# A change to a kernel

A Trainium2 kernel in raw Bass. Each change is traced through the code before it is run; then its result is given, and at the end why.

## The inputs

From the reference program:

~~~python
kernel_name = 'mk_gps_d2_gnn_r8_21a7ee'
~~~

The reference program's inputs, by name, type and shape:

~~~text
x: float32 [1250, 512]
src: int32 [20000]
dst: int32 [20000]
edge_attr_8: float32 [20000, 8]
L0_gnn_ln_g: float32 [512]
L0_gnn_ln_b: float32 [512]
L0_gnn_Wq: float32 [512, 512]
L0_gnn_bq: float32 [512]
L0_gnn_Wk: float32 [512, 512]
L0_gnn_bk: float32 [512]
L0_gnn_Wv: float32 [512, 512]
L0_gnn_bv: float32 [512]
L0_gnn_W1: float32 [512, 512]
L0_gnn_b1: float32 [512]
L0_gnn_W2: float32 [512, 512]
L0_gnn_b2: float32 [512]
L0_mix_Wqkv: float32 [1536, 512]
L0_mix_Wout: float32 [512, 512]
L0_mix_bout: float32 [512]
L0_ffn_Wg: float32 [512, 8]
L0_ffn_bg: float32 [8]
L0_ffn_W1: float32 [8, 512, 256]
L0_ffn_b1: float32 [8, 256]
L0_ffn_W2: float32 [8, 256, 512]
L0_ffn_b2: float32 [8, 512]
L1_gnn_W1l: float32 [512, 512]
L1_gnn_b1l: float32 [512]
L1_gnn_W1r: float32 [512, 512]
L1_gnn_W2l: float32 [512, 512]
L1_gnn_b2l: float32 [512]
L1_gnn_W2r: float32 [512, 512]
L1_gnn_ln1_w: float32 [512]
L1_gnn_ln1_b: float32 [512]
L1_gnn_ln2_w: float32 [512]
L1_gnn_ln2_b: float32 [512]
L1_mix_Wq: float32 [512, 512]
L1_mix_Wk: float32 [512, 512]
L1_mix_Wv: float32 [512, 512]
L1_mix_Wo: float32 [512, 512]
L1_mix_bo: float32 [512]
L1_mix_proj: float32 [266, 64]
L1_ffn_Wg: float32 [512, 16]
L1_ffn_bg: float32 [16]
L1_ffn_We: float32 [16, 512, 512]
L1_ffn_be: float32 [16, 512]
~~~

## The kernel

This version passes the check below. Parts that the changes do not touch are left out, as marked.

~~~python
from collections import namedtuple
from contextlib import ExitStack
import concourse.bass as bass
from concourse import mybir
import numpy as np
P = 128
N = 1250
D = 512
E = 20000
H = 8
HD = D // H
NT = 10
NP = NT * P
LAST = N - (NT - 1) * P
KC = D // P
GRP = [(0, 4), (4, 4), (8, 2)]
CH = [(0, 512), (512, 512), (1024, 256)]
# ... lines 18 to 25 left out
M = 266
# ... lines 27 to 62 left out
    return c, np.broadcast_to(np.arange(NP, dtype=np.float16), (P, NP)).copy()
class Build:
# ... lines 65 to 67 left out
    def over(self, name, new, shape, dt=F32, words=0):
        return self.nc.alloc_sbuf_tensor_at(f"s{self.stage}_{new}", shape, dt, offset=self.where[name] + 4 * words)
    def tools(self, ctx, sems):
        nc = self.nc
        self.stage = n = self.stage + 1
        def sb(name, shape, dt=F32):
            self.where[name] = -(-nc.sbuf_base // 32) * 32
            return ctx.enter_context(nc.sbuf_tensor(f"s{n}_{name}", shape, dt))
        ps = lambda name, shape, dt=F32: ctx.enter_context(nc.psum_tensor(f"s{n}_{name}", shape, dt))
# ... lines 77 to 84 left out
    def semaphore(self, name):
        self.held.append(self.nc.alloc_semaphore(name))
        return self.held[-1]
# ... lines 88 to 97 left out
    def take(self):
        n, k = self.n, len(self.banks)
        self.n += 1
        if n >= k:
            self.pe.wait_ge(self.free, n - k + 1)
        return self.banks[n % k]
    def done(self, ins):
        ins.then_inc(self.full, 1)
# ... lines 106 to 108 left out
    def take(self):
        self.n += 1
        self.eng.wait_ge(self.full, self.n)
        return self.banks[(self.n - 1) % len(self.banks)]
    def done(self, ins):
        ins.then_inc(self.free, 1)
    def all_done(self):
        self.eng.wait_ge(self.free, self.n)
def product(nc, dst, lhs, rhs, first=True, last=True):
    for i, (x, y) in enumerate(zip(lhs, rhs)):
        ins = nc.tensor.matmul(dst, x, y, start=first and i == 0, stop=last and i == len(lhs) - 1)
    return ins
def product3(nc, dst, lh, ll, rh, rl):
    return product(nc, dst, lh + ll + lh, rh + rh + rl)
def tile(x, t):
    return [x[:, c, t * P:(t + 1) * P] for c in range(x.shape[1])]
def chunks(w, c0=0, cw=D):
    return [w[:, c, c0:c0 + cw] for c in range(w.shape[1])]
def transposes(nc, fill, rows, ident, t0, nt, c):
    dst = fill.take()
    for t in range(nt):
        last = nc.tensor.transpose(dst[:, t * P:(t + 1) * P], rows[:, t0 + t, c * P:(c + 1) * P], ident)
# ... lines 131 to 176 left out
        return self.nc.scalar.activation(out, rows, ACT.Identity, scale=self.ln[:, n % 4, 2:3], bias=self.ln[:, n % 4, 3:4])
def row_chunks(w):
    return w.rearrange("(c p) n -> p c n", p=P)
def bcast(v, parts=P):
    return v.rearrange("(a n) -> a n", a=1).broadcast_to([parts, v.shape[0]])
def prepare(b, top):
# ... lines 183 to 192 left out
    b.xnT = psb("xnT", [P, KC, NP])
# ... lines 194 to 199 left out
    ident = cst[:, 0:128]
# ... lines 201 to 208 left out
    with ExitStack() as ctx:
        sb, ps, s = b.tools(ctx, "cst_in iota_in x_in ids_in ew_in gb_in zeroed stats roots root2 scaled xn tp tp_free onehot "
                                "chain_v counted offs_ps based pairs mm mm_free ids rec_ready pad_ready zero_in "
                                "pad_out kv_sb consts lnb")
        w_in = [b.semaphore(f"w_in{i}") for i in range(2)]
# ... lines 214 to 217 left out
        xn = xn_reg[:, :].rearrange("p (t d) -> p t d", t=NT)
# ... lines 219 to 233 left out
        before = sb("before", [EP, EP], BF16)
# ... lines 235 to 300 left out
            def take():
                n[0] += 1
                act.wait_ge(s.tp, n[0])
                return bank[(n[0] - 1) % 4]
# ... lines 305 to 442 left out
        def _(pe):
            n, m = [0], [0]
            def take():
                n[0] += 1
                if n[0] > 4:
                    pe.wait_ge(s.tp_free, n[0] - 4)
                return bank[(n[0] - 1) % 4]
            def fill():
# ... lines 451 to 508 left out
def linear_attention(b, top):
    nc, a, cst = b.nc, b.a, b.cst
    ident = cst[:, 0:128]
    with ExitStack() as ctx:
        sb, ps, s = b.tools(ctx, "fa fa_free fd fd_free kmax kexp qsub qexp qn v_in krow qT_in ctx_in cv ca "
                                "dst_oh dst_ps dst_sb deg_out deg_in degmax q_in")
        w_in = [b.semaphore(f"mw_in{i}") for i in range(3)]
        sb("w_reg", [P, 3 * KC * D])
# ... lines 517 to 567 left out
        def _(pe):
# ... lines 569 to 583 left out
            def rows(dst, wi, t, sem):
# ... lines 585 to 736 left out
def edge_scores(b, top):
# ... lines 738 to 747 left out
    b.mid = top.enter_context(ExitStack())
# ... lines 749 to 754 left out
    with ExitStack() as ctx:
        sb, ps, s = b.tools(ctx, "loaded loaded1 qh ql identb zeroed ids idsT dist away ohT qe prod red wv_in vs vs_free v_sb")
# ... lines 757 to 766 left out
        wv = b.over("AT", "wv", [P, KC, D], F32, KC * NP)
# ... lines 768 to 806 left out
        def _(act):
# ... lines 808 to 815 left out
            for j in range(NT):
                nc.scalar.activation(qh[:, j, :], q_rows[:, j, :], ACT.Copy).then_inc(s.qh, 1)
            act.wait_ge(s.zeroed, 1)
            for k, n in ((0, P), (1, TILES - P)):
                act.wait_ge(s.ids, k + 1)
                nc.scalar.activation(idsT[k][0:n, :], psD[k][0:n, 0:P], ACT.Copy).then_inc(s.idsT, 1)
# ... lines 822 to 824 left out
        def _(dve):
# ... lines 826 to 828 left out
            for j in range(NT):
                dve.wait_ge(s.qh, j + 1)
                nc.vector.tensor_tensor(ql[:, j, :], q_rows[:, j, :], qh[:, j, :], ALU.subtract).then_inc(s.ql, 1)
# ... lines 832 to 835 left out
            def values(k):
                dve.wait_ge(s.vs, k + 1)
                if k == 0:
                    dve.wait_ge(s.wv_in, 32)
# ... lines 840 to 863 left out
        def _(pe):
# ... lines 865 to 880 left out
            for v in range(QUADS):
# ... lines 882 to 884 left out
                for i in quad(v):
# ... lines 886 to 894 left out
                    if (t - V_FROM) % V_EVERY == 0 and 0 <= k <= NT:
                        if k == 0 and c == 0:
                            pe.wait_ge(s.wv_in, 32)
# ... lines 898 to 903 left out
def edge_softmax(b, top):
    nc, cst = b.nc, b.cst
    G = ST // 16
    with ExitStack() as ctx:
        sb, ps, s = b.tools(ctx, "c srep_s tpw tps evac ends sel selc carried squared minus back spread tb fin less fw fw_free row1")
# ... lines 909 to 913 left out
        T = sb("T", [P, G, P])
        M = [sb(f"M{q}", [P, G, P]) for q in range(2)]
# ... lines 916 to 926 left out
        ident = cst[:, 0:128]
# ... lines 928 to 936 left out
        def _(dve):
# ... lines 938 to 984 left out
            def subtract(n):
                g0, g1 = third(n)
                dve.wait_ge(s.fin, n + 1)
                v.tensor_tensor(by_group(g0, g1), Wg[:, g0:g1, :, :].rearrange("p g h t -> p t (g h)"),
                                bank[3 + n][:, 0:(g1 - g0) * P].rearrange("p (x t) -> p t x", t=16), ALU.subtract).then_inc(s.less, 1)
# ... lines 990 to 1035 left out
        def _(act):
            for which, dst in ((0, flat(Ft)), (1, Wt)):
                for n in range(3):
                    w = (min(4 * n + 4, G) - 4 * n) * P
                    act.wait_ge(s.tps, 3 * which + n + 1)
                    nc.scalar.activation(dst[:, 4 * n * P:4 * n * P + w], bank[3 * which + n][:, 0:w], ACT.Copy).then_inc(s.evac, 1)
# ... lines 1042 to 1047 left out
            nc.scalar.activation(Y[:, 2:4, :].rearrange("h q (t g) -> h q t g", t=16),
                                 bank[1][:H, 0:16 * 2 * G].rearrange("h (t q g) -> h q t g", t=16, q=2), ACT.Copy).then_inc(s.carried, 1)
            for q, e in ((0, 0), (1, P - 1)):
# ... lines 1051 to 1054 left out
                nc.scalar.activation(M[q][:, :, :], M[q][:, :, :], ACT.Copy, scale=-BIG).then_inc(s.minus, 1)
# ... lines 1056 to 1064 left out
def edge_sums(b, top):
    nc = b.nc
    with ExitStack() as ctx:
        sb, ps, s = b.tools(ctx, "zeroed made0 made1 oh0 oh1 used ready kept counts rounded stored split cv")
        VB = 8
        arrived = [b.semaphore(f"v_in{i}") for i in range(VB)]
# ... lines 1071 to 1080 left out
        acc = ps("acc", [P, 2, 4, D])
# ... lines 1082 to 1100 left out
        def _(dve):
            link = chain(dve, s.cv)
            nc.vector.memset(zeros[:, :], 0.0).then_inc(s.zeroed, 1)
            def split(k):
# ... lines 1105 to 1108 left out
                nc.vector.tensor_tensor(W3[:, part, 2 * H:3 * H], rest[:, part, :], W3[:, part, H:2 * H],
                                        ALU.subtract).then_inc(s.split, 1)
# ... lines 1111 to 1138 left out
        def _(act):
# ... lines 1140 to 1146 left out
            for j in range(NT):
# ... lines 1148 to 1156 left out
                for out, src in ((b.vals[:, j, :], pV), (b.den[:, j, :], pA[:, 2, 256:256 + 3 * H])):
                    nc.scalar.activation(out, src, ACT.Copy).then_inc(s.kept, 1)
                for k, (c0, cw) in enumerate(CH):
                    nc.scalar.activation(A32[j % 2][:, c0:c0 + cw], pA[:, k, 0:cw], ACT.Copy).then_inc(s.counts, 1)
# ... lines 1161 to 1165 left out
                nc.scalar.activation(b.AT[:, j, :], A32[j % 2][:, :], ACT.Copy).then_inc(s.rounded, 1)
            act.wait_ge(s.kept, 2 * NT)
            act.wait_ge(s.rounded, NT)
    b.mid.close()
# ... lines 1170 to 1175 left out
def block_in(nc, b, k, out, x_in):
    nc.gpsimd.indirect_dma_start(out=out, out_offset=None, in_=b.x_rows,
                                 in_offset=bass.IndirectOffsetOnAxis(ap=b.rows[:, k:k + 1], axis=0)).then_inc(x_in[k % 4], 16)
def attention_out(b, top):
    nc, a, cst = b.nc, b.a, b.cst
    ident = cst[:, 0:128]
# ... lines 1182 to 1184 left out
    b.rows = b.over("den", "rows", [P, BLOCKS], I32, 128)
    b.experts = b.over("den", "experts", [P, 4], I32, 160)
    b.b1 = psb("b1", [P, EXP0, HID0])
    b.x_rows = nc.dram_tensor("x_rows", (NP, D), F32).ap()
    b.wall_in = b.semaphore("wall_in")
    with ExitStack() as ctx:
        sb, ps, s = b.tools(ctx, "fa fa_free fd fd_free fv fv_half fv_free lg lg_free pf pf_free b_in listed routed g_in normed biased stats sd scaled xf cv cp "
                                "consts expd shifted sums hot inv rows stored kept w12h w12l woh wol wo_used mixh mixl vTl")
        EARLY = 4
        wo_in = [b.semaphore(f"wo_in{c}") for c in range(KC)]
        w12h, woh = (b.over("wall", n, [P, KC, D], F32R, (EARLY + i) * 4 * D) for i, n in enumerate(("w12h", "woh")))
# ... lines 1196 to 1201 stand in the diff
        b.wr = [b.over("b12", "wr_first", [P, D])[:, :]] + [wr_in[:, i, :] for i in range(3)]
        bias = b.over("wr_in", "bias", [P, 2, D])
        mixh, mixl = b.over("wr_in", "mixh", [P, KC, P], F32R, D), b.over("xnT", "mixl", [P, KC, NP], F32R)
        rden = b.over("wr_in", "rden", [P, NT, H], F32, 2 * D)
        wg, bg = sb("wg", [P, KC, EXP0]), sb("bg", [P, EXP0])
        place, both = sb("place", [P, EXP0]), sb("both", [P, NT, EXP0], BF16)
        lgs, top8, chosen = b.over("wr_in", "lgs", [P, NT, EXP0], F32, 2 * D + 80), sb("top8", [P, NT, 8]), sb("chosen", [P, 2])
        ix8, two, mp = sb("ix8", [P, 8], U32), b.over("wr_in", "two", [P, NT, 2, EXP0], F32, 2 * D + 160), sb("mp", [P, 2, EXP0])
# ... lines 1210 to 1213 left out
        lower, all1 = (b.over("wr_in", n, [P, P], BF16, o) for n, o in (("lower", 2 * D + 320), ("all1", 2 * D + 384)))
# ... lines 1215 to 1230 left out
        XB, YB = 4, 3
        x_in = [b.semaphore(f"x_in{i}") for i in range(XB)]
        y_out = [b.semaphore(f"y_out{i}") for i in range(YB)]
        over = lambda name, shape, words: b.over("xnT", name, shape, F32, words)
# ... lines 1235 to 1238 left out
        hT = [over(f"hT{i}", [P, 2, P], 7 * D + i * HID0) for i in range(2)]
# ... lines 1240 to 1248 left out
        def _(sp):
            sp.dma_start(bias[:, 0, :], bcast(a["L0_gnn_b2"])).then_inc(s.b_in, 16)
            sp.dma_start(bias[:, 1, :], bcast(a["L0_mix_bout"])).then_inc(s.b_in, 16)
# ... lines 1252 to 1259 left out
            for t in range(NT):
                if t == NT - 1:
                    sp.wait_ge(s.fd, NT)
                    for e in range(EARLY, EXP0):
                        expert_in(sp, b, e)
                sp.wait_ge(s.xf, t + 1)
                sp.dma_start(b.x_rows[t * P:(t + 1) * P, :], vals[:, t, :]).then_inc(s.kept if t < 6 else s.stored, 16)
            for k in range(BLOCKS):
                sp.wait_ge(z.ysb, k + 1)
                sp.dma_start(y_slots[k * P:(k + 1) * P, :], y[k % YB][:, :]).then_inc(y_out[k % YB], 16)
                if k == 2:
                    sp.wait_ge(s.routed, 1)
                    sp.dma_start(b.wl[:, :, :], row_chunks(a["L1_gnn_W1lT"])).then_inc(z.wl_in, 16)
                    for c in range(KC):
                        sp.dma_start(b.wr[c], a["L1_gnn_W1rT"][c * P:(c + 1) * P, :]).then_inc(z.wl_in, 16)
# ... lines 1275 to 1278 left out
        def _(pool):
            link = chain(pool, s.cp)
            pool.wait_ge(s.b_in, 32)
            link(nc.gpsimd.tensor_tensor(bias[:, 0, :], bias[:, 0, :], bias[:, 1, :], ALU.add))
            link(nc.gpsimd.tensor_tensor(bias[:, 0, :], bias[:, 0, :], b.b12[:, :], ALU.add))
            def mixed(t):
# ... lines 1285 to 1289 left out
                nc.gpsimd.tensor_tensor(mixl[:, :, t * P:(t + 1) * P], x, mixh[:, :, :], ALU.subtract).then_inc(s.mixl, 1)
# ... lines 1291 to 1299 left out
            pool.wait_ge(s.rows, 1)
# ... lines 1301 to 1306 left out
        def _(dve):
# ... lines 1308 to 1319 left out
            for c in range(KC):
                dve.wait_ge(s.w12h, c + 1)
                v.tensor_tensor(w12l[:, c, :], b.w12[:, c, :], w12h[:, c, :], ALU.subtract).then_inc(s.w12l, 1)
# ... lines 1323 to 1329 left out
            def low(t):
                src = turned_v.take()
                if t >= 2:
                    dve.wait_ge(s.fd, t - 1)
# ... lines 1334 to 1337 left out
            for c in range(KC):
                dve.wait_ge(s.woh, c + 1)
                v.tensor_tensor(wol[:, c, :], wo[:, c, :], woh[:, c, :], ALU.subtract).then_inc(s.wol, 1)
# ... lines 1341 to 1441 left out
            v.tensor_copy(b.rows[:, :], lgb[0][:, 0:BLOCKS]).then_inc(s.rows, 1)
# ... lines 1443 to 1446 left out
            v.tensor_tensor(lgs[:, :, :], lgs[:, :, :], top8[:, :, 0:1].broadcast_to([P, NT, EXP0]), ALU.subtract).then_inc(s.shifted, 1)
# ... lines 1448 to 1478 left out
        def _(act):
            turned_v = Emptier(act, bank[0:2], s.fv, s.fv_half)
            full = Emptier(act, bank[2:3], s.fa, s.fa_free)
            def high(t):
                src = turned_v.take()
                if t >= 2:
                    act.wait_ge(s.fd, t - 1)
                turned_v.done(nc.scalar.activation(vTh[t % 2][:, :, :], src[:, :].rearrange("p (c n) -> p c n", c=KC), ACT.Copy))
            for c in range(KC):
                nc.scalar.activation(w12h[:, c, :], b.w12[:, c, :], ACT.Copy).then_inc(s.w12h, 1)
            high(0)
            high(1)
            for c in range(KC):
                act.wait_ge(wo_in[c], 16)
                nc.scalar.activation(woh[:, c, :], wo[:, c, :], ACT.Copy).then_inc(s.woh, 1)
            for t in range(NT + 1):
                if t:
                    norm.apply(act, vals[:, t - 1, :], R0[:, t - 1, :], t - 1).then_inc(s.xf, 1)
# ... lines 1497 to 1506 left out
            def turned_x(k):
# ... lines 1508 to 1510 left out
                nc.scalar.activation(xT[k % 2][:, :, :], xTb[k % 2][:, :].rearrange("p (c n) -> p c n", c=KC), ACT.Copy).then_inc(z.xts, 1)
# ... lines 1512 to 1516 left out
            def turned_h(k):
# ... lines 1518 to 1520 left out
                nc.scalar.activation(hT[k % 2][:, :, :], hTb[k % 2][:, 0:HID0].rearrange("p (c n) -> p c n", c=2), ACT.Copy).then_inc(z.hts, 1)
# ... lines 1522 to 1531 left out
        def _(pe):
            fv = Filler(pe, bank[0:2], s.fv, s.fv_free)
            fa = Filler(pe, bank[2:3], s.fa, s.fa_free)
            fd = Filler(pe, bank[3:5], s.fd, s.fd_free)
            def turn(fill, t):
                dst = fill.take()
                for c in range(KC):
                    last = nc.tensor.transpose(dst[:, c * P:(c + 1) * P], vals[:, t, c * P:(c + 1) * P], ident)
                fill.done(last)
            def logits(t):
                pe.wait_ge(s.fa_free, t + 1)
                if t >= 2:
                    pe.wait_ge(s.lg_free, t - 1)
                product(nc, lgb[t % 2][:, 0:EXP0], tile(mixT, t), chunks(wg, 0, EXP0)).then_inc(s.lg, 1)
# ... lines 1546 to 1558 left out
            for t in range(NT + 2):
# ... lines 1560 to 1565 left out
                if t < NT:
                    dst = fd.take()
                    pe.wait_ge(s.mixl, t + 1)
                    xh, xl = chunks(mixh, 0, P), tile(mixl, t)
                    product(nc, dst[:, :], xh + xl + xh, chunks(woh) * 2 + chunks(wol), last=False).then_inc(s.wo_used, 1)
                    pe.wait_ge(s.fv_free, t + 1)
                    xh, xl = chunks(vTh[t % 2], 0, P), chunks(vTl[t % 2], 0, P)
# ... lines 1573 to 1576 left out
                if 1 <= t <= NT:
                    pe.wait_ge(s.xf, t)
# ... lines 1579 to 1596 left out
            def turn_x(k):
                pe.wait_ge(x_in[k % XB], 16 * (k // XB + 1))
# ... lines 1599 to 1613 left out
            def turn_h(k):
# ... lines 1615 to 1617 left out
                for m in range(2):
                    last = nc.tensor.transpose(hTb[k % 2][:, m * P:(m + 1) * P], h[k % 2][:, m * P:(m + 1) * P], ident)
                last.then_inc(z.ht, 1)
            def second(k):
# ... lines 1622 to 1624 left out
                for m in range(2):
                    last = nc.tensor.matmul(secb[k % 2][:, :], hT[k % 2][:, m, :],
# ... lines 1627 to 1637 left out
                if k + 2 < BLOCKS:
                    turn_x(k + 2)
                second(k)
            for r in regs:
                pe.free_register(r)
    b.route.close()
    b.fold.close()
def sage(b, top):
    nc, a, cst = b.nc, b.a, b.cst
# ... lines 1647 to 1659 stand in the diff
        R0, xn, xnT, AT = b.R0, b.vals, b.xnT, b.AT
        GB = 4
        g_in = [b.semaphore(f"g_in{i}") for i in range(GB)]
        yg = [h[:, 6 + i, :] for i in range(GB)]
        E3 = 3 * EXP0
        b2 = b.over("y_lo", "b2", [E3, D], F32, 6 * D)
        combT = b.over("y_lo", "combT", [E3, NP], F32R, 7 * D)
        comb3 = b.over("y_lo", "comb3", [P, NT, E3], F32R, 7 * D + NP)
        b2_hi, b2_parts = b.over("y_hi", "b2_hi", [E3, D], F32R, 8 * D), b.over("y_hi", "b2_parts", [E3, D], F32R, 9 * D)
        third = sb("third", [E3, 1])
        T = [P, KC, NP]
# ... lines 1671 to 1676 stand in the diff
        LEFT = NT * (H * VW - D)
        wkl = b.wkl = b.over("y_lo", "wkl", [P, KC, D], F32R, LEFT)
        b.where_xh, b.where_v32 = b.where["h"], b.where["y_hi"]
        b.where_wkl, b.where_wkh = b.where["y_lo"] + 4 * LEFT, b.where["y_lo"] + 4 * (LEFT + H * M)
        wkh = b.wkh = b.over("y_lo", "wkh", [P, KC, D], F32R, LEFT + H * M)
        A32 = b.over("AT", "A32", [P, NT, NP])
        VEC = (("L1_gnn_b1l", "L1_gnn_ln1_w", "L1_gnn_ln1_b"), ("L1_gnn_b2l", "L1_gnn_ln2_w", "L1_gnn_ln2_b"))
        block = ctx.enter_context(nc.Block())
        @block.sync
        def _(sp):
            for i in range(3):
                sp.dma_start(b2[i * EXP0:(i + 1) * EXP0, :], a["L0_ffn_b2"]).then_inc(s.b2_in, 16)
            few = sp.value_load(b.few[0:1, 0:1], min_val=0, max_val=1)
            with sp.If(few == 0):
                sp.dma_start(A32[:, :, :], b.AT_dram).then_inc(s.at_in, 16)
            for i in range(2):
                if i:
                    sp.wait_ge(s.z_in, NT)
                    sp.dma_start(wl[:, :, :], row_chunks(a["L1_gnn_W2lT"])).then_inc(s.w_in, 16)
                    for c in range(KC):
                        sp.dma_start(wr[c], a["L1_gnn_W2rT"][c * P:(c + 1) * P, :]).then_inc(s.w_in, 16)
                else:
                    sp.wait_ge(s.acc, 4)
                sp.dma_start(vec[:, 0, :], bcast(a[VEC[i][0]])).then_inc(s.b_in, 16)
                if i:
# ... lines 1702 to 1708 stand in the diff
        @block.tensor
        def _(pe):
            fa = Filler(pe, bank[:2], s.fa, s.fa_free)
            fy = Filler(pe, bank[2:4], s.fy, s.fy_free)
            fd = Filler(pe, bank[4:6], s.fd, s.fd_free)
            few = pe.value_load(b.few[0:1, 0:1], min_val=0, max_val=1)
            for n, (t0, nt) in enumerate(GRP):
                pe.wait_ge(s.c24, 3)
                if n == 2:
                    pe.wait_ge(s.cbs, 1)
                for t in range(nt):
                    last = nc.tensor.transpose(bank[6 + n % 2][:E3, t * P:(t + 1) * P], comb3[:, t0 + t, :].bitcast(F32), ident)
                last.then_inc(s.cbt, 1)
            pe.wait_ge(s.cbs, 3)
            pe.wait_ge(s.b_st, 1)
            def expert_bias(t):
                if t >= 2:
                    pe.wait_ge(s.bbs, t - 1)
# ... lines 1727 to 1757 stand in the diff
                        for t in range(NT):
# ... lines 1759 to 1764 stand in the diff
            for t in range(NT):
                dst = fv.take()
                fv.done(product3(nc, dst[:, :], tile(xh, t), tile(xl, t), chunks(wvh), chunks(wvl)))
        @block.scalar
        def _(act):
# ... lines 1770 to 1783 stand in the diff
            act.wait_ge(s.b2_in, 48)
            nc.scalar.activation(b2_hi[:, :], b2[:, :], ACT.Copy).then_inc(s.b_hi, 1)
            for n, (t0, nt) in enumerate(GRP):
                act.wait_ge(s.cbt, n + 1)
                nc.scalar.activation(combT[:, t0 * P:(t0 + nt) * P], bank[6 + n % 2][:E3, 0:nt * P], ACT.Copy).then_inc(s.cbs, 1)
            for t in range(NT + 2):
                if t < NT:
                    norm.root(act, t)
                    norm.apply(act, xn[:, t, :], R0[:, t, :], t).then_inc(s.xn, 1)
                    rows_in(0, t)
                if t >= 2:
# ... lines 1795 to 1816 stand in the diff
                fv.done(nc.scalar.activation(v32[:, t, :, 0:HD], src[:, :].rearrange("p (h d) -> p h d", h=H), ACT.Copy))
                if t == 1:
                    act.wait_ge(s.wk_in, 16)
                if t in (1, 2):
                    for c in range(2 * t - 2, 2 * t):
                        nc.scalar.activation(wkh[:, c, :], wk[:, c, :], ACT.Copy).then_inc(s.wkh, 1)
        @block.vector
        def _(dve):
            v = nc.vector
            link = chain(dve, s.cv)
            fy = Emptier(dve, bank[2:4], s.fy_half, s.fy_free)
            fd = Emptier(dve, bank[4:6], s.fd, s.fd_free)
            v.tensor_copy(comb3[:, :, 0:EXP0], b.comb[:, :, :]).then_inc(s.c24, 1)
            dve.wait_ge(s.c24, 1)
            v.tensor_tensor(comb3[:, :, EXP0:2 * EXP0], b.comb[:, :, :], comb3[:, :, 0:EXP0], ALU.subtract).then_inc(s.c24, 1)
            v.tensor_copy(comb3[:, :, 2 * EXP0:E3], comb3[:, :, 0:EXP0]).then_inc(s.c24, 1)
            link(v.tensor_scalar(third[:, :], cst[:E3, 603:604], 2.0 * EXP0, -1.0, ALU.is_ge, ALU.mult))
            link(v.tensor_scalar(rdeg[:, :], b.deg[:, :], 1.0, None, ALU.max))
            link(v.reciprocal(rdeg[:, :], rdeg[:, :]))
# ... lines 1836 to 1841 stand in the diff
                if t == 0:
                    dve.wait_ge(s.b_in, 16 * (layer + 1))
                src = fd.take()
                fd.done(v.tensor_tensor((h, xn)[layer][:, t, :], src[:, :], vec[:, 0, :], ALU.add))
                dve.wait_ge(s.fd_free, fd.n)
                dve.sem_inc(s.z_in, 1)
            def expert_sums(t):
                for k in range(2):
                    n = 2 * t + k
                    dve.wait_ge(g_in[n % GB], 16 * (n // GB + 1))
                    if k:
                        dve.wait_ge(s.acc, n)
                    v.scalar_tensor_tensor(out=R0[:, t, :], in0=yg[n % GB], scalar=b.best[:, t, k:k + 1], in1=R0[:, t, :],
                                           op0=ALU.mult, op1=ALU.add).then_inc(s.acc, 1)
                dve.wait_ge(s.acc, 2 * t + 2)
                dve.wait_ge(s.bb, t + 1)
                v.tensor_tensor(R0[:, t, :], R0[:, t, :], bank[6 + t % 2][:, :], ALU.add).then_inc(s.bbs, 1)
                dve.wait_ge(s.bbs, t + 1)
            for t in range(NT + 2):
                if t < NT:
                    expert_sums(t)
                    norm.stats(dve, link, R0[:, t, :], t)
                    norm.scales(dve, link, t)
                if t >= 2:
                    y_low_and_z(0, t - 2)
            for layer, out in ((0, h), (1, xn)):
# ... lines 1868 to 1873 stand in the diff
                        src = fd.take()
                        fd.done(v.scalar_tensor_tensor(out=out[:, t, :], in0=src[:, :], scalar=rdeg[:, t:t + 1], in1=out[:, t, :],
                                                       op0=ALU.mult, op1=ALU.add))
                        fd.all_done()
# ... lines 1878 to 1890 stand in the diff
                    if t >= 3 and layer == 0:
# ... lines 1892 to 1908 stand in the diff
                    if t < NT:
                        pool.wait_ge(s.hw, layer * NT + t + 1)
                        nc.gpsimd.tensor_tensor(out[:, t, :], out[:, t, :], vec[:, 2, :], ALU.add).then_inc(s.hb, 1)
                    if t:
                        u = t - 1
                        pool.wait_ge((s.h1, s.hb)[layer], layer * NT + u + 1)
# ... lines 1915 to 1920 stand in the diff
    EPS = 1e-4
    NORM = float(HD) ** -0.25
    VW = HD + 1
    with ExitStack() as ctx:
        sb, ps, s = b.tools(ctx, "w_in whs wls p_in p_zero ones_in bo biased cv "
                                "fs fs_free fk fk_free sqs sq_used dg_free qin "
                                "km km_free gm gx gx_free kbias ek ek_free ekb ctx_in ct ct_free kb_ps kb_in "
                                "dq dq_free kmx qbias rden scaled tq tq_free used oq_half oq_free fo fo_free o_in scr "
                                "g_in stats sd normed xf tr tr_free sums mean lgp idx sc ex gate gp xhi xlo weh wel be_in fe fe_free y out_s")
        T = [P, KC, NP]
        kf = b.over("AT", "kf", T, F32)
        wst = b.over("AT", "wst", [P, KC, D], F32, 2 * KC * NP)
# ... lines 1933 to 1935 left out
        sb("gap", [P, 8 * D - (H + 6) * M - 4])
        sb("xh_reg", [P, KC * NP])
        sb("v_reg", [P, NT * H * VW])
        xh, xl, v32 = b.xh, b.xl, b.v32
# ... lines 1940 to 1942 left out
        heads_of = lambda x, cw, i: x[:cw, 12 * i:12 * i + 12, :].rearrange("p (q b) d -> p q b d", b=3)[:, :, 0:3:2, :]
        placed = lambda x, cw, i, h: x[:cw, 12 * i + 3 * (h // 2) + h % 2:12 * i + 3 * (h // 2) + h % 2 + 2, :].rearrange("p b d -> p (b d)")
# ... lines 1945 to 1947 left out
        WH = [b.wkh, b.over("E0", "WqH", [P, KC, D], F32R), b.over("E1", "WoH", [P, KC, D], F32R)]
        WL = [b.wkl, b.over("E1", "WqL", [P, KC, D], F32R), b.over("cT", "WoL", [P, KC, D], F32R)]
# ... lines 1950 to 1957 left out
        bo = b.over("AT", "bo", [P, D], F32, 2 * KC * NP + KC * D)
        we_in = [b.semaphore(f"we_in{c}") for c in range(KC)]
        wg, bg, be = sb("wg", [P, KC, EXP1]), sb("bg", [1, EXP1]), sb("be", [P, D])
# ... lines 1961 to 1964 left out
        xf, xfT = b.over("AT", "xf", [P, NT, D]), b.over("AT", "xfT", T, F32, KC * NP)
# ... lines 1966 to 1974 left out
        def _(sp):
# ... lines 1976 to 1979 left out
            for i in range(2):
                if i:
                    sp.wait_ge(s.wls, i)
                sp.dma_start(wst[:, :, :], row_chunks(a[W[i]])).then_inc(s.w_in, 16)
# ... lines 1984 to 1999 left out
        def _(pool):
            g = nc.gpsimd
            g.memset(pj[:, :, :], 0.0).then_inc(s.p_zero, 1)
            def split(i):
                pool.wait_ge(s.w_in, 16 * (i + 1))
                g.tensor_copy(WH[i + 1][:, :, :], wst[:, :, :]).then_inc(s.whs, 1)
                pool.wait_ge(s.whs, i + 1)
                g.tensor_tensor(WL[i + 1][:, :, :], wst[:, :, :], WH[i + 1][:, :, :], ALU.subtract).then_inc(s.wls, 1)
# ... lines 2008 to 2027 left out
        def _(pe):
# ... lines 2029 to 2141 left out
            for t in range(NT + 2):
# ... lines 2143 to 2145 left out
                if t >= 2:
                    pe.wait_ge(s.xf, t - 1)
# ... lines 2148 to 2153 left out
            product(nc, bank[6][0:1, 0:EXP1], [mean[:, c:c + 1] for c in range(KC)], chunks(wg, 0, EXP1)).then_inc(s.lgp, 1)
# ... lines 2155 to 2158 left out
            for t in range(NT):
                dst = fe.take()
                cols = slice(t * P, (t + 1) * P)
                pe.wait_ge(s.xlo, t + 1)
# ... lines 2163 to 2169 left out
        def _(act):
            f = nc.scalar.activation
            fs = Emptier(act, bank[0:4], s.fs, s.fs_free)
            def transposed(nsq):
                for k in range(KC * len(CH)):
# ... lines 2175 to 2178 left out
                    f(sq[k % 2][:, 0:cw], src[:, 0:cw], ACT.Square, scale=NORM).then_inc(s.sqs, 1)
# ... lines 2180 to 2183 left out
            for r in range(2):
# ... lines 2185 to 2192 left out
                for h in range(4):
                    f(cT[:VW, 4 * r + h, :], bank[4 + h][:VW, 0:M], ACT.Copy).then_inc(s.ctx_in, 1)
# ... lines 2195 to 2205 left out
            for k in range(len(GH) + 3):
# ... lines 2207 to 2214 left out
                if k >= 3:
                    t0, nt, h = GH[k - 3]
                    if h % 2:
                        act.wait_ge(s.used, 2 * NT + k - 2)
                        f(xh[:, h // 2, t0 * P:(t0 + nt) * P], bank[6 + ((k - 3) // 2) % 2][:, 0:nt * P], ACT.Copy).then_inc(s.oq_half, 1)
# ... lines 2220 to 2227 left out
            for t in range(NT + 3):
                if t < NT:
                    norm.root(act, t)
                if 1 <= t <= NT:
                    norm.apply(act, xf[:, t - 1, :], R0[:, t - 1, :], t - 1).then_inc(s.xf, 1)
# ... lines 2233 to 2242 left out
            for t in range(NT):
                f(fh[:, :, t * P:(t + 1) * P], xfT[:, :, t * P:(t + 1) * P], ACT.Copy).then_inc(s.xhi, 1)
            act.wait_ge(s.sc, 1)
            f(sc[:, 2, :], sc[:, 1, :], ACT.Exp).then_inc(s.ex, 1)
            for c in range(KC):
                act.wait_ge(we_in[c], 16)
                f(weh[:, c, :], wes[:, c, :], ACT.Copy).then_inc(s.weh, 1)
        @block.vector
        def _(dve):
# ... lines 2252 to 2258 left out
            def half_norms(i):
                dve.wait_ge(s.sq_used, i * KC * len(CH))
# ... lines 2261 to 2279 left out
            v.tensor_scalar(kb[:, :, :], diag[:, 0, :, :], -1.0, g1[:, 1:2], ALU.mult, ALU.subtract).then_inc(s.kbias, 1)
# ... lines 2281 to 2291 left out
            for k in range(len(GH) + 3):
# ... lines 2293 to 2303 left out
                if k < len(GH):
                    t0, nt, h = GH[k]
                    for t in range(t0, t0 + nt):
# ... lines 2307 to 2310 left out
                        v.tensor_tensor(qb[:, t, h:h + 1], qmax[:, t, h:h + 1], diag[:, 1, t, h:h + 1], ALU.subtract).then_inc(s.qbias, 1)
# ... lines 2312 to 2387 left out
~~~

## The check

Each version is built for the chip and then run in the instruction-level simulator with its race detector on. The run must end, and the outputs must be finite and agree with the reference within bounds. A version can fail by a data race, a semaphore race, a deadlock, NaN or inf, wrong values, a read of memory that it has not written, or a refusal by the build. The simulator fills memory that was never written with NaN and refuses most reads of bytes that still belong to an earlier tile.

## Change 1, to the kernel above

~~~diff
--- before.py
+++ after.py
@@ -1196,6 +1196,7 @@
         wo, wol = (b.over("wall", n, [P, KC, D], dt, (EARLY + 2) * 4 * D) for n, dt in (("wo", F32), ("wol", F32R)))
         w12l = b.over("w12", "w12l", [P, KC, D], F32R)
         vTh, vTl = ([b.over("wall", f"{n}{i}", [P, KC, P], F32R, 7 * 4 * D + (2 * k + i) * D) for i in range(2)] for k, n in enumerate(("vTh", "vTl")))
+        sb("gap", [P, 112])
         sb("wr_in", [P, 3 * D])
         b.wl = b.over("w12", "wl", [P, KC, D])
         wr_in = b.over("wr_in", "wr_rest", [P, 3, D])
@@ -1647,13 +1648,19 @@
     ident = cst[:, 0:128]
     with ExitStack() as ctx:
         sb, ps, s = b.tools(ctx, "fa fa_free fy fy_half fy_free fd fd_free stats sd scaled xn z_in hn hw hb h1 cv  "
-                                "mid at_in w_in b_in lnv_in x3a wv_in wk_in xh xl wvh wvl wkh wkl fv fv_free b2_in c24 cbt cbs b_hi b_st bb bbs acc")
+                                "mid at_in w_in b_in lnv_in x3a wv_in wk_in whi wll wrl xf xlo x_out x_in xh xl wvh wvl wkh wkl fv fv_free b2_in c24 cbt cbs b_hi b_st bb bbs acc")
         sb("w_reg", [P, 5 * D])
         wl, wr = b.wl, b.wr
         vec = sb("vec", [P, 3, D])
         h = sb("h", [P, NT, D])
         y_hi, y_lo = sb("y_hi", [P, NT, D], F32R), sb("y_lo", [P, NT, D], F32R)
-        hT = [sb(f"hT{i}", [P, KC, P]) for i in range(2)]
+        xhi = [sb(f"xhi{i}", [P, KC, P], F32R) for i in range(2)]
+        xlo = [b.over("xnT", f"xlo{i}", [P, KC, P], F32R, (8 + i) * D) for i in range(2)]
+        wlh, wrh = (b.over("xnT", n, [P, KC, D], F32R, k * KC * D) for k, n in enumerate(("wlh", "wrh")))
+        wll = b.over("w_reg", "wll", [P, KC, D], F32R)
+        wr_low = b.over("wr_in", "wr_low", [P, 3, D], F32R)
+        wrl = [b.over("w_reg", "wrl_first", [P, D], F32R, KC * D)[:, :]] + [wr_low[:, i, :] for i in range(3)]
+        xT_dram = nc.dram_tensor("xT_dram", (P, KC, NP), F32).ap()
         rdeg = sb("rdeg", [P, NT])
         norm = RowNorm(nc, sb, "n", s.stats, s.sd, s.scaled)
         bank = [ps(f"bank{i}", [P, D]) for i in range(8)]
@@ -1671,6 +1678,7 @@
         xh, xl = b.xh, b.xl = b.over("h", "xh", T, F32R), b.over("xnT", "xl", T, F32R)
         wv, wvl = b.over("w_reg", "wv", [P, KC, D]), b.over("w_reg", "wvl", [P, KC, D], F32R)
         wvh = sb("wvh", [P, KC, D], F32R)
+        xf = b.over("wvh", "xf", [P, KC, P])
         wk = b.over("AT", "wk", [P, KC, D], F32, 2 * KC * NP)
         VW = HD + 1
         v32 = b.v32 = b.over("y_hi", "v32", [P, NT, H, VW])
@@ -1702,7 +1710,15 @@
                     sp.wait_ge(s.h1, NT)
                 for j in (1, 2):
                     sp.dma_start(vec[:, j, :], bcast(a[VEC[i][j]])).then_inc(s.lnv_in, 16)
+                if i == 0:
+                    for t in range(NT):
+                        sp.wait_ge(s.xf, t + 1)
+                        sp.dma_start(xT_dram[:, :, t * P:(t + 1) * P], xf[:, :, :]).then_inc(s.x_out, 16)
+            sp.wait_ge(s.x_out, 16 * NT)
             sp.wait_ge(s.fd, 3 * NT)
+            sp.wait_ge(s.xlo, 2 * NT)
+            for c0, cw in CH:
+                sp.dma_start(xnT[:, :, c0:c0 + cw], xT_dram[:, :, c0:c0 + cw]).then_inc(s.x_in, 16)
             sp.dma_start(wv[:, :, :], row_chunks(a["L1_mix_Wv"])).then_inc(s.wv_in, 16)
             sp.wait_ge(s.fd, 4 * NT)
             sp.dma_start(wk[:, :, :], row_chunks(a["L1_mix_Wk"])).then_inc(s.wk_in, 16)
@@ -1727,31 +1743,34 @@
                 nc.tensor.matmul(bank[6 + t % 2][:, :], combT[:, t * P:(t + 1) * P], b2_parts[:, :], start=True, stop=True).then_inc(s.bb, 1)
             expert_bias(0)
             expert_bias(1)
-            for layer, rows in ((0, xn), (1, h)):
-                for t in range(NT + 1):
-                    if layer and t == 1:
-                        pe.wait_ge(s.w_in, 16 * (KC + 1))
-                    if t:
-                        u = t - 1
-                        pe.wait_ge(s.fa_free, layer * NT + u + 1)
-                        x = tile(xnT, u) if layer == 0 else [hT[u % 2][:, c, :] for c in range(KC)]
-                        dst = fy.take()
-                        fy.done(product(nc, dst[:, :], x, chunks(wl)))
-                    if t < NT:
-                        pe.wait_ge((s.xn, s.h1)[layer], t + 1)
-                        dst = fa.take()
-                        for c in range(KC):
-                            last = nc.tensor.transpose(dst[:, c * P:(c + 1) * P], rows[:, t, c * P:(c + 1) * P], ident)
-                        fa.done(last)
-                        if layer == 0 and t + 2 < NT:
-                            expert_bias(t + 2)
-                    if t:
-                        dst = fd.take()
-                        fd.done(product(nc, dst[:, :], x, wr))
+            def turn(layer, t):
+                pe.wait_ge((s.xn, s.h1)[layer], t + 1)
+                dst = fa.take()
+                for c in range(KC):
+                    last = nc.tensor.transpose(dst[:, c * P:(c + 1) * P], (xn, h)[layer][:, t, c * P:(c + 1) * P], ident)
+                fa.done(last)
+                if layer == 0 and t + 2 < NT:
+                    expert_bias(t + 2)
+            def parts(fill, layer, t, high, low):
+                pe.wait_ge(s.fa_free, layer * NT + t + 1)
+                pe.wait_ge(s.xlo, layer * NT + t + 1)
+                dst = fill.take()
+                fill.done(product3(nc, dst[:, :], chunks(xhi[t % 2], 0, P), chunks(xlo[t % 2], 0, P), high, low))
+            turn(0, 0)
+            for layer in range(2):
+                for t in range(NT):
+                    if t and t + 1 < NT:
+                        turn(layer, t + 1)
+                    pe.wait_ge(s.wll, KC * (layer + 1))
+                    parts(fy, layer, t, chunks(wlh), chunks(wll))
+                    if t == 0 and layer == 0:
+                        turn(0, 1)
+                    pe.wait_ge(s.wrl, KC * (layer + 1))
+                    parts(fd, layer, t, chunks(wrh), wrl)
                 pe.wait_ge(s.fy_free, NT * (layer + 1))
-                n = fd.n
+                n, m = fd.n, fa.n
                 for yes, A, dt in ((1, AT, F32R), (0, A32, F32)):
-                    fd.n = n
+                    fd.n, fa.n = n, m
                     with pe.If(few == yes):
                         if not yes:
                             pe.wait_ge(s.at_in, 16)
@@ -1759,6 +1778,8 @@
                             dst = fd.take()
                             fd.done(product(nc, dst[:, :], [A[:, k, t * P:(t + 1) * P] for k in range(NT) for _ in range(2)],
                                             [y[:, k, :].bitcast(dt) for k in range(NT) for y in (y_hi, y_lo)]))
+                            if layer == 0 and t >= NT - 3 and t < NT - 1:
+                                turn(1, t - NT + 3)
             fv = Filler(pe, bank[6:8], s.fv, s.fv_free)
             pe.wait_ge(s.xl, len(CH))
             pe.wait_ge(s.wvl, KC)
@@ -1770,14 +1791,24 @@
             fa = Emptier(act, bank[:2], s.fa, s.fa_free)
             fy = Emptier(act, bank[2:4], s.fy, s.fy_half)
             def rows_in(layer, t):
+                n = layer * NT + t
                 src = fa.take()
-                if layer:
-                    if t >= 2:
-                        act.wait_ge(s.fd, NT * 2 + t - 1)
-                    out = hT[t % 2][:, :, :]
-                else:
-                    out = xnT[:, :, t * P:(t + 1) * P]
-                fa.done(nc.scalar.activation(out, src[:, :].rearrange("p (c n) -> p c n", c=KC), ACT.Copy))
+                if n:
+                    act.wait_ge(s.xlo, n)
+                    act.wait_ge(s.x_out, 16 * min(n, NT))
+                nc.scalar.activation(xf[:, :, :], src[:, :].rearrange("p (c n) -> p c n", c=KC), ACT.Copy).then_inc(s.xf, 1)
+                if t >= 2:
+                    act.wait_ge(s.fd, 2 * layer * NT + t - 1)
+                elif layer:
+                    act.wait_ge(s.fd, NT)
+                fa.done(nc.scalar.activation(xhi[t % 2][:, :, :], src[:, :].rearrange("p (c n) -> p c n", c=KC), ACT.Copy))
+            def w_high(c):
+                nc.scalar.activation(wlh[:, c, :] if c < KC else wrh[:, c - KC, :], wl[:, c, :] if c < KC else wr[c - KC], ACT.Copy
+                                     ).then_inc(s.whi, 1)
+            def x_high(c0, cw):
+                nc.scalar.activation(xh[:, :, c0:c0 + cw], xnT[:, :, c0:c0 + cw], ACT.Copy).then_inc(s.xh, 1)
+            for c in range(2 * KC):
+                w_high(c)
             def y_high(t):
                 src = fy.take()
                 fy.done(nc.scalar.activation(y_hi[:, t, :], src[:, :], ACT.Copy))
@@ -1795,22 +1826,31 @@
                     y_high(t - 2)
             for layer, rows in ((0, h), (1, xn)):
                 if layer:
-                    for t in range(NT + 1):
-                        if t < NT:
-                            rows_in(1, t)
-                        if t:
-                            y_high(t - 1)
+                    rows_in(1, 1)
+                    for t in range(NT):
+                        y_high(t)
+                        if t + 2 < NT:
+                            rows_in(1, t + 2)
                     act.wait_ge(s.mid, NT)
-                    for c0, cw in CH:
-                        nc.scalar.activation(xh[:, :, c0:c0 + cw], xnT[:, :, c0:c0 + cw], ACT.Copy).then_inc(s.xh, 1)
-                    act.wait_ge(s.wv_in, 16)
-                    for c in range(KC):
-                        nc.scalar.activation(wvh[:, c, :], wv[:, c, :], ACT.Copy).then_inc(s.wvh, 1)
+                    act.wait_ge(s.xlo, 2 * NT)
                 for t in range(NT + 1):
                     if t < NT:
                         norm.root(act, NT * (layer + 1) + t)
                     if t:
                         norm.apply(act, rows[:, t - 1, :], rows[:, t - 1, :], NT * (layer + 1) + t - 1).then_inc(s.hn, 1)
+                    if layer == 0 and 2 <= t < 2 + KC:
+                        act.wait_ge(s.w_in, 16 * (KC + 1))
+                        w_high(2 * t - 4)
+                        w_high(2 * t - 3)
+                    if layer == 0 and t == 8:
+                        rows_in(1, 0)
+                    if layer and 4 <= t < 4 + len(CH):
+                        act.wait_ge(s.x_in, 16 * (t - 3))
+                        x_high(*CH[t - 4])
+                    if layer and 7 <= t < 9:
+                        act.wait_ge(s.wv_in, 16)
+                        for c in range(2 * t - 14, 2 * t - 12):
+                            nc.scalar.activation(wvh[:, c, :], wv[:, c, :], ACT.Copy).then_inc(s.wvh, 1)
             fv = Emptier(act, bank[6:8], s.fv, s.fv_free)
             for t in range(NT):
                 src = fv.take()
@@ -1836,6 +1876,14 @@
             dve.wait_ge(s.b_hi, 1)
             v.scalar_tensor_tensor(out=b2_parts[:, :], in0=b2_hi[:, :], scalar=third[:, 0:1], in1=b2[:, :], op0=ALU.mult,
                                    op1=ALU.add).then_inc(s.b_st, 1)
+            for c in range(KC):
+                dve.wait_ge(s.whi, c + 1)
+                v.tensor_tensor(wll[:, c, :], wl[:, c, :], wlh[:, c, :], ALU.subtract).then_inc(s.wll, 1)
+            def x_low(t):
+                dve.wait_ge(s.fa_free, NT + t + 1)
+                if t >= 2:
+                    dve.wait_ge(s.fd, 2 * NT + t - 1)
+                v.tensor_tensor(xlo[t % 2][:, :, :], xf[:, :, :], xhi[t % 2][:, :, :], ALU.subtract).then_inc(s.xlo, 1)
             def y_low_and_z(layer, t):
                 src = fy.take()
                 fy.done(v.tensor_tensor(y_lo[:, t, :], src[:, :], y_hi[:, t, :], ALU.subtract))
@@ -1868,6 +1916,8 @@
                 if layer:
                     for t in range(NT):
                         y_low_and_z(1, t)
+                        if t + 2 < NT:
+                            x_low(t + 2)
                 dve.wait_ge(s.lnv_in, 32 * (layer + 1))
                 for t in range(NT + 3):
                     if t < NT:
@@ -1878,13 +1928,14 @@
                         norm.stats(dve, link, out[:, t, :], NT * (layer + 1) + t)
                     if 1 <= t <= NT:
                         norm.scales(dve, link, NT * (layer + 1) + t - 1)
-                    if layer and 1 <= t <= len(CH):
-                        c0, cw = CH[t - 1]
-                        dve.wait_ge(s.xh, t)
+                    if layer and 5 <= t < 5 + len(CH):
+                        c0, cw = CH[t - 5]
+                        dve.wait_ge(s.xh, t - 4)
                         v.tensor_tensor(xl[:, :, c0:c0 + cw], xnT[:, :, c0:c0 + cw], xh[:, :, c0:c0 + cw], ALU.subtract).then_inc(s.xl, 1)
-                    if layer and 4 <= t < 4 + KC:
-                        dve.wait_ge(s.wvh, t - 3)
-                        v.tensor_tensor(wvl[:, t - 4, :], wv[:, t - 4, :], wvh[:, t - 4, :], ALU.subtract).then_inc(s.wvl, 1)
+                    if layer and 8 <= t < 10:
+                        for c in range(2 * t - 16, 2 * t - 14):
+                            dve.wait_ge(s.wvh, c + 1)
+                            v.tensor_tensor(wvl[:, c, :], wv[:, c, :], wvh[:, c, :], ALU.subtract).then_inc(s.wvl, 1)
                     if 2 <= t <= NT + 1:
                         dve.wait_ge(s.hn, layer * NT + t - 1)
                         v.tensor_tensor(out[:, t - 2, :], out[:, t - 2, :], vec[:, 1, :], ALU.mult).then_inc(s.hw, 1)
@@ -1892,17 +1943,38 @@
                         dve.wait_ge(s.hb, t - 2)
                         v.scalar_tensor_tensor(out=h[:, t - 3, :], in0=h[:, t - 3, :], scalar=0.0, in1=xn[:, t - 3, :],
                                                op0=ALU.max, op1=ALU.add).then_inc(s.h1, 1)
+                    if layer == 0 and t in (9, 11):
+                        x_low((t - 9) // 2)
             for c in range(KC):
                 dve.wait_ge(s.wkh, c + 1)
                 v.tensor_tensor(wkl[:, c, :], wk[:, c, :], wkh[:, c, :], ALU.subtract).then_inc(s.wkl, 1)
         @block.gpsimd
         def _(pool):
+            def w_low(i, c):
+                n = 2 * KC * i + c
+                pool.wait_ge(s.whi, n + 1)
+                if c < KC:
+                    nc.gpsimd.tensor_tensor(wll[:, c, :], wl[:, c, :], wlh[:, c, :], ALU.subtract).then_inc(s.wll, 1)
+                else:
+                    nc.gpsimd.tensor_tensor(wrl[c - KC], wr[c - KC], wrh[:, c - KC, :], ALU.subtract).then_inc(s.wrl, 1)
+            def x_low(t):
+                pool.wait_ge(s.fa_free, t + 1)
+                if t >= 2:
+                    pool.wait_ge(s.fd, t - 1)
+                nc.gpsimd.tensor_tensor(xlo[t % 2][:, :, :], xf[:, :, :], xhi[t % 2][:, :, :], ALU.subtract).then_inc(s.xlo, 1)
             for n in range(2 * NT):
+                if n == GB:
+                    for c in range(KC, 2 * KC):
+                        w_low(0, c)
+                if n >= GB and n % 2 == 0:
+                    x_low(n // 2 - 2)
                 if n >= GB:
                     pool.wait_ge(s.acc, n - GB + 1)
                 nc.gpsimd.indirect_dma_start(out=yg[n % GB], out_offset=None, in_=b.y_slots,
                                              in_offset=bass.IndirectOffsetOnAxis(ap=b.pos[:, n // 2, n % 2:n % 2 + 1], axis=0)
                                              ).then_inc(g_in[n % GB], 16)
+            x_low(NT - 2)
+            x_low(NT - 1)
             for layer, out in ((0, h), (1, xn)):
                 pool.wait_ge(s.lnv_in, 32 * (layer + 1))
                 for t in range(NT + 1):
@@ -1915,6 +1987,8 @@
                         if layer:
                             pool.wait_ge(s.mid, u + 1)
                         nc.gpsimd.tensor_tensor(R0[:, u, :], R0[:, u, :], out[:, u, :], ALU.add).then_inc((s.mid, s.x3a)[layer], 1)
+                    if layer == 0 and 2 <= t < 2 + 2 * KC:
+                        w_low(1, t - 2)
 def performer(b, top):
     nc, a, cst = b.nc, b.a, b.cst
     ident = cst[:, 0:128]
~~~

### Trace

1. Hunks in order.
- attention_out: `sb("gap", [P, 112])` moves `wr_in` up 448 bytes.
- sage declarations: new semaphores. `xhi` replaces `hT`. `xlo`, `wlh`, `wrh` lie over `xnT`; `wll` and `wrl_first` over `w_reg`; `wr_low` over `wr_in`; `xT_dram` is new.
- `xf` lies over `wvh`.
- SP: ten stores of `xf` to `xT_dram` on `x_out`; three loads into `xnT` on `x_in`.
- PE: `turn`, `parts`; layer 1's first two turns sit inside the aggregation `If`.
- ACT: `rows_in` writes `xf` and `xhi`; adds `w_high`, `x_high`; `xh` and `wvh` are made inside the norm loop.
- DVE: `wll` for layer 0, `x_low` for layer 1, later slots for `xl` and `wvl`.
- Pool: `w_low`, and `x_low` for layer 0.

2. Space over `xnT`. It has KC*NP = 4*1280 = 5120 words = 10*D. `wlh` takes 0..4D, `wrh` 4D..8D, `xlo0` 8D..9D, `xlo1` 9D..10D. The fit is exact and disjoint.

3. Does `wr_low` destroy `wr`? `wr_rest` and `wr_low` both start at `wr_in` with shape [P, 3, D]. The subtraction is therefore in place, chunk by chunk, after `pool.wait_ge(s.whi, n + 1)`, so ACT has already read that chunk. `wll` over `w_reg` is likewise in place if `w_reg` stands where `w12` and `b12` stood. Those lines are left out, as is the distance from `wvh` to `wr_in`. No finding rests on them.

4. Can Pool block the gathers in layer 0? At n=4 it does `w_low(0, 4..7)`, needing `whi` 5..8; ACT issues all eight `w_high` first. `x_low(0)` needs `fa_free` 1, hence `xn` 1, hence gathers 0 and 1, already issued. At n=8, `x_low(2)` needs `turn(0, 2)`: `xn` 3, which uses gathers 4 and 5, issued at n=4 and 5. Generally `x_low(k)` stands at n=2k+4 and needs gathers up to 2k+1. The last two follow the loop. `expert_bias(k+2)` inside `turn(0, k)` needs `bbs` k+1, given by `expert_sums(k)`. No cycle.

5. `xf` reuse. `rows_in` number n waits for `xlo` >= n and `x_out` >= 16*min(n, NT). For n=1 the store of block 0 must have landed, and SP reaches it after `s.acc` 4, which needs only gathers 0..3. Store t waits for `xf` t+1, and ACT raises that only after `x_out` 16*t. Hence one store is in flight at a time, and `x_out`'s partial counts are unambiguous. For layer 1, n>=10, all stores have landed.

6. `xhi` and `xlo` slots. `xhi[t%2]` at t=2 waits for `fd` 1, the second reader of block 0. In layer 1, t=0 and 1 wait for `fd` 10; t=2 waits for 2*10+1 = 21, and t=9 for 28. The count of `fd` is 10 after the first products, 20 after aggregation, 30 after layer 1's products. `x_low` uses the same numbers. These agree.

7. Two engines increment `xlo` and `wll`. Can the order mix? Pool brings `xlo` to 10; DVE's first needs `fa_free` 11, which ACT gives only after `xlo` 10. Pool's layer 1 `w_low` needs `whi` 9, which follows `w_in` 80, then `z_in` 10, then PE's wait for `wll` 4. Both orders are fixed.

8. Weight reload. SP waits for `z_in` NT before overwriting `wl` and `wr`; that implies all ten `fd` products and the earlier `fy` ones ended. ACT waits for 16*(KC+1) = 80, the complete sum of five loads, so it does not matter which load supplies which part. `wlh` is overwritten after the same point.

9. Layer switch. PE calls `turn(1, 0)` after aggregation product 7 and `turn(1, 1)` after 8; they need `h1` 1 and 2, made at DVE t=3 and 4. Both branches restore `fa.n` to m, so either ends at m+2. ACT's `rows_in(1, 0)` at t=8 feeds DVE's `x_low(0)` at t=9. `rows_in(1, 1)` follows ACT's loop and needs `xlo` 11; DVE's `x_low(1)` is at t=11, past the scales of block 9 that ACT needs. In layer 1, `turn(1, 2)` comes at PE t=1, and DVE issues `x_low(2)` after `y_low_and_z(1, 0)`. This advances without a cycle.

10. Final loads into `xnT`. SP waits for `x_out` 160, `fd` 30 and `xlo` 20, so PE's readers of `wlh`, `wrh` and `xlo` have ended and the DRAM copy is complete. Overwriting is safe. Then:
`for c0, cw in CH: sp.dma_start(xnT[:, :, c0:c0 + cw], ...).then_inc(s.x_in, 16)`
Three loads go out with no wait between them, all on one semaphore. ACT does not wait for the sum 48 at once. It has `act.wait_ge(s.x_in, 16 * (t - 3))` at t=4, 5, 6: 16, 32, 48, and reads chunk 0, 1, 2 after each.

11. Can `x_in` >= 16 be met before chunk 0 has landed? Each load adds its 16 in pieces from separate DMA engines. The Trainium skill's DMA page (DMA: Bandwidth & Descriptors) says completion is not FIFO for an issuing engine, and that with two DMAs in flight on one semaphore a later one's early increments can fill the count of the earlier. With 12 from load 0 and 4 from load 1 the wait passes while part of columns 0..511 of `xnT` is still arriving. `x_high(0, 512)` would then read it. The same holds for 32.

12. Does anything else order those loads with ACT? `act.wait_ge(s.xlo, 2 * NT)` precedes the loads. `mid` and the norm semaphores do not depend on `x_in`. SP's `wv_in` load is issued after them, but ACT waits for it only at t=7. `x_out` differs, as step 5 shows. Nothing closes the question for the first two waits.

13. Remaining: `wvh` overwrites `xf` after `xlo` 20, and any overlap with `wrl` after `wv_in`, which follows `fd` 30. `xl` over `xnT` is in place and waits for `xh` t-4, with t from 5. These close.

14. The forecast: the waits at 16 and 32 on `x_in` can be met by increments of different loads, whatever the schedule, since all three are issued together. The underlying read race is a consequence, and the ambiguous wait comes first. No deadlock or earlier fault appears in the printed lines; a semaphore race is expected.

Verdict before the run: it fails with a semaphore race (chance of passing: 9 in 100).

### Result

The version failed with a semaphore race.

~~~text
SemaphoreRace: Activation (I-24976) waits for semaphore $131 x_in_14 >= 16, which can be met by SP (I-22882) (incremented it to 16) and also by SP (I-22884) (incremented it to 48): on hardware the wait may pass after either.
~~~

## Trying a fix

Steps 10 to 12 found this: SP I-22882 is likely chunk 0's load and I-22884 a later one, and Activation I-24976 is `x_high`'s first wait, on x_in_14 >= 16. Each chunk needs its own semaphore; the wait for 32 has the same fault. The prefetch stays.

~~~diff
--- before.py
+++ after.py
@@ -1649,5 +1649,6 @@
     with ExitStack() as ctx:
         sb, ps, s = b.tools(ctx, "fa fa_free fy fy_half fy_free fd fd_free stats sd scaled xn z_in hn hw hb h1 cv  "
-                                "mid at_in w_in b_in lnv_in x3a wv_in wk_in whi wll wrl xf xlo x_out x_in xh xl wvh wvl wkh wkl fv fv_free b2_in c24 cbt cbs b_hi b_st bb bbs acc")
+                                "mid at_in w_in b_in lnv_in x3a wv_in wk_in whi wll wrl xf xlo x_out xh xl wvh wvl wkh wkl fv fv_free b2_in c24 cbt cbs b_hi b_st bb bbs acc")
+        xr_in = [b.semaphore(f"xr_in{i}") for i in range(len(CH))]
         sb("w_reg", [P, 5 * D])
         wl, wr = b.wl, b.wr
@@ -1718,6 +1719,6 @@
             sp.wait_ge(s.fd, 3 * NT)
             sp.wait_ge(s.xlo, 2 * NT)
-            for c0, cw in CH:
-                sp.dma_start(xnT[:, :, c0:c0 + cw], xT_dram[:, :, c0:c0 + cw]).then_inc(s.x_in, 16)
+            for i, (c0, cw) in enumerate(CH):
+                sp.dma_start(xnT[:, :, c0:c0 + cw], xT_dram[:, :, c0:c0 + cw]).then_inc(xr_in[i], 16)
             sp.dma_start(wv[:, :, :], row_chunks(a["L1_mix_Wv"])).then_inc(s.wv_in, 16)
             sp.wait_ge(s.fd, 4 * NT)
@@ -1846,5 +1847,5 @@
                         rows_in(1, 0)
                     if layer and 4 <= t < 4 + len(CH):
-                        act.wait_ge(s.x_in, 16 * (t - 3))
+                        act.wait_ge(xr_in[t - 4], 16)
                         x_high(*CH[t - 4])
                     if layer and 7 <= t < 9:
~~~

Each of the three semaphores gets one load's 16 and one wait for 16, so no other load can satisfy it. The indices 0, 1, 2 match t = 4, 5, 6. Two more semaphores are held than before, under names not used in the printed lines. The loads still follow `x_out` 160, `fd` 30 and `xlo` 20. The main risk is a hidden fault in left-out lines, such as the layout around `wr_in` and `wvh`. Chance of passing: 80 in 100.

The patched version passed the check.

The run confirms that one semaphore per chunk removes the reported race, and no other fault showed in the check; the check runs in a simulator, not on a chip. The patch cures the fault: each wait counts the full 16 of the load that it guards. The three loads can still overlap and the change stays whole, at the price of two more semaphores. "Each chunk needs its own semaphore" is too strict: a wait for 48 before the first `x_high` would also be sound, but it would hold chunk 0 back until all three loads have landed. The risk in left-out lines did not show.

## Why change 1 failed

The deciding rule is in the Trainium skill's DMA page: completion is not FIFO, and two DMAs in flight on one semaphore can let a wait pass before the first has landed. By that page the values could be wrong on a chip: `x_high` could read columns of `xnT` still holding old bytes. Before the change ACT wrote `xnT` itself in `rows_in`, so no load stood before `xh`.

The trace in hindsight. Steps 10 to 12 decided it and hold. The message confirms the first stepped wait; the failure at 32 is not shown by it, though the same code and rule support it. The wait for 48 was sound, being the full sum of the three loads.

Step 6 is false in "`x_low` uses the same numbers". `rows_in` waits for `fd` 10 at t=0 and 1 of layer 1, while the DVE `x_low` waits on `fd` only when `t >= 2`. For t=0 and 1 it is ordered through `fa_free` 11 and 12, which ACT gives after its own wait for 10, so the conclusion stands.

Step 3 left the placement of `w_reg` and the distance from `wvh` to `wr_in` to lines left out, and rested no finding on them. The patched version passed without a change there.

To carry over. When a wait counts only some of the DMAs that increment its semaphore, check that each increment it does not count is ordered after the wait, or after the increments that it counts, as the stores on `x_out` are. If neither holds, as with loads issued together, give each piece that is waited for its own semaphore, or wait for the full sum.
